# A change to a kernel

A Trainium2 kernel in Tile. Each change is traced through the code before it is run; then its result is given, and at the end why.

## The inputs

From the reference program:

~~~python
kernel_name = 'mk_metaformer_d2_conv_nhwc128_524ca1'
~~~

The reference program's inputs, by name, type and shape:

~~~text
x: float32 [4, 64, 64, 128]
L0_conv_w_qkv: float32 [128, 384]
L0_conv_w_out: float32 [128, 128]
L0_conv_b_out: float32 [128]
L0_ffn_W: float32 [128, 128]
L0_ffn_V: float32 [128, 128]
L0_ffn_gamma: float32 [128]
L0_ffn_beta: float32 [128]
L1_conv_in_proj_w: float32 [512, 128]
L1_conv_conv_w: float32 [256, 1, 3, 3]
L1_conv_conv_b: float32 [256]
L1_conv_x_proj_w: float32 [4, 40, 256]
L1_conv_dt_proj_w: float32 [4, 256, 8]
L1_conv_dt_proj_b: float32 [4, 256]
L1_conv_A_logs: float32 [1024, 16]
L1_conv_Ds: float32 [1024]
L1_conv_norm_g: float32 [256]
L1_conv_norm_b: float32 [256]
L1_conv_out_proj_w: float32 [128, 256]
L1_ffn_gate_w: float32 [64, 128]
L1_ffn_gate_b: float32 [64]
L1_ffn_weight1: float32 [64, 129, 512]
L1_ffn_weight2: float32 [64, 513, 128]
~~~

## The kernel

This version passes the check below. Parts that the changes do not touch are left out, as marked.

~~~python
from contextlib import ExitStack
import concourse.bass as bass
import concourse.tile as tile
from concourse import mybir
from concourse._compat import with_exitstack
from concourse.masks import make_identity
F32 = mybir.dt.float32
AF = mybir.ActivationFunctionType
ALU = mybir.AluOpType
AX = mybir.AxisListType
PSUM = bass.MemoryType.PSUM
DRAM = bass.MemoryType.DRAM
P = 128
B, HW, C = 4, 64, 128
L = HW * HW
CH = 512
NCH = L // CH
RPC = CH // HW
HEADS, DH = 4, 32
D, N, R, K = 256, 16, 8, 4
ND = D // P
NB, BLOCK = 4, 114
DT_ROWS = 0, 96
LP = -(-L // (NB * BLOCK)) * NB * BLOCK
E, HID, TOPK = 64, 512, 8
# ... lines 26 to 29 left out
def chunk(c):
    return slice(c * CH, (c + 1) * CH)
def tokens(t):
    return slice(t * P, (t + 1) * P)
# ... lines 34 to 36 left out
def layer_norm(nc, ps, work, mean_of, x, out, eps):
    n = len(x)
    mean = ps.tile([P, CH], F32, tag="mm", name="ln_mean")
# ... lines 40 to 46 left out
    var = ps.tile([P, CH], F32, tag="mm", name="ln_var")
# ... lines 48 to 50 left out
    nc.scalar.activation(sd, var, AF.Sqrt, bias=eps)
# ... lines 52 to 54 left out
def constant(nc, pool, value, name, shape=(P, 1)):
    t = pool.tile(list(shape), F32, name=name, tag=name)
    nc.vector.memset(t, value)
    return t
# ... lines 59 to 72 left out
def attention_of_small(ctx, tc, a, x1, wx, flag):
    nc = tc.nc
    cst = ctx.enter_context(tc.tile_pool(name="at_c", bufs=1))
    NJ = L // P
    KB = 3
    SB = 3
    ident = cst.tile([P, P], F32, name="ident")
    make_identity(nc, ident)
    mean_of = constant(nc, cst, 1.0 / C, "mean_of", (P, P))
    ones = constant(nc, cst, 1.0, "ones", (P, DH))
    eps6 = constant(nc, cst, 1e-6, "eps6")
    eps5 = constant(nc, cst, 1e-5, "eps5")
# ... lines 85 to 90 left out
    same_head = constant(nc, cst, 0.0, "same_head", (P, P))
# ... lines 92 to 95 left out
    def prepare(b, big, work, ps):
# ... lines 97 to 99 left out
        sums = work.tile([P, 2, NCH], F32, tag="sums", name="sums")
        for c in range(NCH):
# ... lines 102 to 105 left out
            for n, (t, w) in enumerate(((q, wq), (k, wk))):
# ... lines 107 to 114 left out
            for j in range(4):
                nc.tensor.matmul(pt[:, j, :], ln[:, tokens(j)], wv, start=True, stop=True)
# ... lines 117 to 123 left out
        for n, (t, gain, name) in enumerate(((q, 1.0, "q"), (k, 10.0, "k"))):
# ... lines 125 to 130 left out
            kept.append(d)
# ... lines 132 to 134 left out
    def groups_of(b, c, work, q, k, v):
        for t0 in range(0, NJ, KB):
            n = min(KB, NJ - t0)
            w = work.tile([P, KB, HEADS, CH], F32, tag="w", name="w", bufs=3)
            for u in range(0, n * HEADS, SB):
                yield b, c, q, k, v, t0, n, w, range(u, min(u + SB, n * HEADS))
    def attend(stream, work, ps):
        def scores(b, c, q, k, v, t0, n, w, units):
            s = ps.tile([P, SB, CH], F32, tag="s", name="s")
            for j, u in enumerate(units):
                t, i = divmod(u, HEADS)
                rows = slice(DH * i, DH * i + DH)
                nc.tensor.matmul(
                    s[:, j, :], k[rows, tokens(t0 + t)], q[rows, chunk(c)], start=True, stop=True
# ... lines 149 to 152 left out
        def weighted(av, b, c, q, k, v, t0, n, w, units):
            for u in units:
                t, i = divmod(u, HEADS)
                rows = slice(DH * i, DH * i + DH)
                nc.tensor.matmul(
                    av[rows, :],
                    v[:, t0 + t, rows],
# ... lines 160 to 163 left out
        def added(t0, n, w):
            total = work.tile([P, HEADS, CH], F32, tag="total", name="total")
            nc.vector.tensor_add(total, w[:, 0], w[:, 1])
            if n == 3:
                nc.vector.tensor_add(total, total, w[:, 2])
            return t0, n, total
        def counted(den, t0, n, total):
            for i in range(HEADS):
                nc.tensor.matmul(
                    den[DH * i : DH * i + DH, :],
                    ones,
                    total[:, i, :],
# ... lines 176 to 185 left out
        def projected(b, c, o):
# ... lines 187 to 190 left out
            nc.vector.scalar_tensor_tensor(x, s[:, 0, :], bo, x, ALU.add, ALU.add)
            nc.sync.dma_start(x1[b][:, chunk(c)], x)
        ahead = []
        def next_scores():
            group = next(stream, None)
            if group is not None:
                scores(*group)
                ahead.append(group)
        next_scores()
        next_scores()
        sums, quotient, n_groups = [], None, 0
        while ahead:
            group = ahead.pop(0)
            b, c, _, _, _, t0, n, w, units = group
# ... lines 205 to 211 left out
            if units[-1] + 1 == n * HEADS:
                sums.append(added(t0, n, w))
# ... lines 214 to 219 left out
            if quotient is not None and (n_groups == 6 or not ahead):
# ... lines 221 to 226 left out
    ):
        kept = [prepare(b, big, work, ps) for b in range(B)]
        nc.vector.tensor_mul(largest[:, 2, :], largest[:, 0, :], largest[:, 1, :])
        pt = ps.tile([P, CH], F32, tag="qk", name="bound_ps")
# ... lines 231 to 233 left out
        pt = ps.tile([P, CH], F32, tag="qk", name="bound_t_ps")
        nc.tensor.matmul(pt[0:1, :P], bound, ident, start=True, stop=True)
# ... lines 236 to 243 left out
    ):
        def load(b):
            got = []
            for name, d in zip("qkv", kept[b]):
                t = big.tile(list(d.shape), F32, tag=name, name=f"{name}_at_{b}")
                nc.sync.dma_start(t, d)
                got.append(t)
            return got
        def stream():
            ahead = load(0)
            for b in range(B):
# ... lines 255 to 257 left out
                for c in range(NCH):
                    yield from groups_of(b, c, work, *now)
# ... lines 260 to 263 left out
    ):
        for b in range(B):
            for c in range(NCH):
# ... lines 267 to 273 left out
                nc.scalar.copy(t, pt)
                nc.sync.dma_start(wx[b][:, chunk(c)], t)
@with_exitstack
def attention_of_any(ctx, tc, a, x1, wx):
    nc = tc.nc
    cst = ctx.enter_context(tc.tile_pool(name="at_c", bufs=1))
    big = ctx.enter_context(tc.tile_pool(name="at_b", bufs=2))
    work = ctx.enter_context(tc.tile_pool(name="at_w", bufs=2))
    dram = ctx.enter_context(tc.tile_pool(name="at_d", bufs=2, space=DRAM))
    ps = ctx.enter_context(tc.tile_pool(name="at_p", bufs=2, space=PSUM))
    ident = cst.tile([P, P], F32, name="ident")
    make_identity(nc, ident)
    mean_of = constant(nc, cst, 1.0 / C, "mean_of", (P, P))
    eps6 = constant(nc, cst, 1e-6, "eps6")
    eps5 = constant(nc, cst, 1e-5, "eps5")
# ... lines 289 to 294 left out
    NJ = L // P
# ... lines 296 to 302 left out
    def heads(b, p, ln):
# ... lines 304 to 308 left out
        ):
            t = big.tile([P, L], F32, tag=name, name=f"{name}_{b}_{p}")
            sums = work.tile([P, NCH], F32, tag="sums", name="sums")
            for c in range(NCH):
                pt = ps.tile([P, CH], F32, tag="mm", name="qk_ps")
# ... lines 314 to 325 left out
            got.append(t)
# ... lines 327 to 330 left out
    def values(b, p, ln):
        v = big.tile([P, NJ, 2, 2 * DH], F32, tag="v", name=f"v_{b}_{p}", bufs=1)
        nc.gpsimd.memset(v[:, :, :, DH:], 1.0)
        for g in range(NJ // 8):
            pt = ps.tile([P, 8, 2, DH], F32, tag="mm", name="v_ps")
            for j in range(8):
                nc.tensor.matmul(
                    pt[:, j, :, :],
                    ln[:, tokens(8 * g + j)],
                    wv[:, 64 * p : 64 * p + 64],
                    start=True,
                    stop=True,
                )
            nc.vector.tensor_copy(v[:, 8 * g : 8 * g + 8, :, 0:DH], pt)
        return v
    def attend(b, p, x, q, k, v):
        part = work.tile([P, 2, NJ, NCH], F32, tag="part", name="part", bufs=1)
        for t in range(NJ):
            for c in range(NCH):
                s = ps.tile([P, 2, CH], F32, tag="s", name="s_max")
                for i in range(2):
                    nc.tensor.matmul(
                        s[:, i, :],
                        q[i][:, tokens(t)],
# ... lines 355 to 358 left out
                nc.vector.reduce_max(part[:, :, t, c], s, axis=AX.X)
        top = work.tile([P, 2, NJ], F32, tag="top", name="top")
        nc.vector.tensor_reduce(top, part, AX.X, ALU.max, negate=True)
        for i in range(2):
            pt = ps.tile([P, CH], F32, tag="mm", name="top_ps")
            nc.tensor.matmul(pt[:NJ, :P], top[:, i, :], ident, start=True, stop=True)
# ... lines 365 to 372 left out
        for c in range(NCH):
            def weights(t):
                s = ps.tile([P, 2, CH], F32, tag="s", name="s")
                for i in range(2):
                    nc.tensor.matmul(
                        s[:, i, :],
                        k[:, tokens(t)],
# ... lines 380 to 407 left out
            pt = ps.tile([P, CH], F32, tag="mm", name="o_ps")
            nc.tensor.matmul(pt, wo[:, p, :], o, start=True, stop=True)
            if p == 0:
                nc.vector.scalar_tensor_tensor(
                    x[:, chunk(c)], pt, bo, x[:, chunk(c)], ALU.add, ALU.add
# ... lines 413 to 415 left out
    def finish(b, x):
        nc.sync.dma_start(x1[b], x)
        for c in range(NCH):
            ln = work.tile([P, CH], F32, tag="ln_o", name="ln_o", bufs=1)
            layer_norm(nc, ps, work, mean_of, [x[:, chunk(c)]], [ln], eps5)
            pt = ps.tile([P, CH], F32, tag="mm", name="wx_ps")
            nc.tensor.matmul(pt, w_ffn, ln, start=True, stop=True)
            t = work.tile([P, CH], F32, tag="wx_o", name="wx_o", bufs=1)
            nc.scalar.copy(t, pt)
# ... lines 425 to 429 left out
    for n, (b, p) in enumerate(units):
        now = *ahead, values(b, p, ln[b])
# ... lines 432 to 440 left out
def rnn(ctx, tc, a, x1, wx, x2):
    nc = tc.nc
    cst = ctx.enter_context(tc.tile_pool(name="rn_c", bufs=1))
    work = ctx.enter_context(tc.tile_pool(name="rn_w", bufs=2))
    ident = cst.tile([P, P], F32, name="ident")
    make_identity(nc, ident)
    vt = loaded(nc, cst, a["v_ffn"], "v_ffn")
    affine = loaded(nc, cst, a["bn"], "bn")
    eps5 = constant(nc, cst, 1e-5, "eps5")
    half = constant(nc, cst, 0.5, "half")
# ... lines 451 to 461 left out
    nc.scalar.activation(t[:, 0:1], mv[:, 1:2], AF.Sqrt, bias=eps5)
# ... lines 463 to 466 left out
    for b in range(B):
        nc.vector.tensor_scalar(
            z[:, b, :], z[:, b, :], t[:, 2:3], t[:, 4:5], ALU.mult, ALU.add
        )
    moved = cst.tile([P, B * NCH], F32, name="moved")
    with tc.tile_pool(name="rn_p", bufs=2, space=PSUM) as ps:
        pt = ps.tile([P, CH], F32, tag="one", name="guess_ps", bufs=1)
# ... lines 474 to 476 left out
        for c in range(NCH):
            for b in range(B):
                nc.scalar.activation(
# ... lines 480 to 482 left out
                    bias=guess,
                )
            for sweep in range(SWEEPS):
                for b in range(B):
# ... lines 487 to 491 left out
                    if sweep + 1 < SWEEPS:
                        nc.scalar.activation(now, s, AF.Sigmoid)
                        continue
# ... lines 495 to 510 left out
        pt = ps.tile([P, CH], F32, tag="one", name="most_ps", bufs=1)
        nc.tensor.matmul(pt[0:1, :P], most, ident, start=True, stop=True)
# ... lines 513 to 516 left out
    with tc.If(nc.values_load(flag) > 0):
        one_by_one(tc, ident, vt, z, y, x1, x2)
def one_by_one(tc, ident, vt, z, y, x1, x2):
# ... lines 520 to 523 left out
    ):
# ... lines 525 to 527 left out
        for c in range(L // steps):
            pt = ps.tile([P, steps, B], F32, tag="step", name="step")
            nc.tensor.matmul(
                pt,
                ident,
# ... lines 533 to 555 left out
def selective_scan(ctx, tc, a, x2, x3):
    dram = ctx.enter_context(tc.tile_pool(name="ss_d", bufs=1, space=DRAM))
    def stored(name):
        return [
            [dram.tile([P, ND, LP], F32, tag=f"{name}{b}{o}", name=f"{name}_{b}_{o}") for o in "rc"]
            for b in range(B)
        ]
    us, ys = stored("u"), stored("y")
    gates = [
        [dram.tile([P, ND, CH], F32, tag=f"z{b}{c}", name=f"z_{b}_{c}") for c in range(NCH)]
# ... lines 566 to 568 left out
    scans(tc, a, us, ys)
    scan_outputs(tc, a, x2, ys, gates, x3)
@with_exitstack
def scan_inputs(ctx, tc, a, x2, us, gates):
    nc = tc.nc
    cst = ctx.enter_context(tc.tile_pool(name="si_c", bufs=1))
    big = ctx.enter_context(tc.tile_pool(name="si_b", bufs=1))
    work = ctx.enter_context(tc.tile_pool(name="si_w", bufs=2))
    ps = ctx.enter_context(tc.tile_pool(name="si_p", bufs=4, space=PSUM))
    ident = cst.tile([P, P], F32, name="ident")
    make_identity(nc, ident)
    mean_c = constant(nc, cst, 1.0 / C, "mean_c", (P, P))
    eps6 = constant(nc, cst, 1e-6, "eps6")
    w_in = loaded(nc, cst, a["w_in"], "w_in")
    w_conv = loaded(nc, cst, a["w_conv"], "w_conv")
    b_conv = loaded(nc, cst, a["b_conv"], "b_conv")
    zeros = constant(nc, cst, 0.0, "zeros", (P, LP - L))
    taps = [(0, 0)] + [
        (dy, dx) for dy in (-1, 0, 1) for dx in (-1, 0, 1) if (dy, dx) != (0, 0)
    ]
    diag = cst.tile([P, ND, 9, P], F32, name="diag")
    for h in range(ND):
        for n in range(9):
            nc.vector.tensor_scalar_mul(diag[:, h, n, :], ident, w_conv[:, h, n : n + 1])
    for b in range(B):
        ln = big.tile([P, L], F32, tag="ln", name=f"ln_{b}")
        for c in range(NCH):
            x = work.tile([P, CH], F32, tag="x", name="x")
            nc.sync.dma_start(x, x2[b][:, chunk(c)])
            layer_norm(nc, ps, work, mean_c, [x], [ln[:, chunk(c)]], eps6)
        xin = big.tile([P, ND, L], F32, tag="xin", name=f"xin_{b}")
        for c in range(NCH):
            z = work.tile([P, ND, CH], F32, tag="z", name="z")
            for h in range(2 * ND):
                pt = ps.tile([P, CH], F32, tag="mm", name="in_ps")
                nc.tensor.matmul(
                    pt, w_in[:, h * P : (h + 1) * P], ln[:, chunk(c)], start=True, stop=True
                )
                if h < ND:
                    nc.vector.tensor_copy(xin[:, h, chunk(c)], pt)
                else:
                    nc.scalar.activation(z[:, h - ND, :], pt, AF.Silu)
            nc.sync.dma_start(gates[b][c], z)
        for h in range(ND):
            u = big.tile([P, L], F32, tag="u", name=f"u_{b}", bufs=2)
            image = xin[:, h, :].rearrange("p (h w) -> p h w", w=HW)
            for c in range(NCH):
                pt = ps.tile([P, RPC, HW], F32, tag="conv", name="conv_ps")
                for n, (dy, dx) in enumerate(taps):
                    top, end = max(c * RPC, -dy), min((c + 1) * RPC, HW - dy)
                    left, right = max(0, -dx), min(HW, HW - dx)
                    nc.tensor.matmul(
                        pt[:, top - c * RPC : end - c * RPC, left:right],
                        diag[:, h, 3 * (dy + 1) + dx + 1, :],
                        image[:, top + dy : end + dy, left + dx : right + dx],
                        start=n == 0,
                        stop=n == len(taps) - 1,
                    )
                nc.scalar.activation(
                    u[:, chunk(c)],
                    pt.rearrange("p h w -> p (h w)"),
                    AF.Silu,
                    bias=b_conv[:, h : h + 1],
                )
            by_columns = big.tile([P, L], F32, tag="uc", name=f"uc_{b}", bufs=2)
            nc.gpsimd.tensor_copy(
                by_columns.rearrange("p (w h) -> p w h", w=HW),
                u.rearrange("p (h w) -> p w h", w=HW),
            )
            for o, t in enumerate((u, by_columns)):
                nc.sync.dma_start(us[b][o][:, h, :L], t)
                nc.sync.dma_start(us[b][o][:, h, L:], zeros)
@with_exitstack
def scans(ctx, tc, a, us, ys):
    nc = tc.nc
    cst = ctx.enter_context(tc.tile_pool(name="sc_c", bufs=1))
    work = ctx.enter_context(tc.tile_pool(name="sc_w", bufs=2))
    dram = ctx.enter_context(tc.tile_pool(name="sc_d", bufs=4, space=DRAM))
    ps = ctx.enter_context(tc.tile_pool(name="sc_p", bufs=2, space=PSUM))
    T, W, NS, Q = BLOCK, NB * BLOCK, 4, N // 4
# ... lines 649 to 655 stand in the diff
    make_identity(nc, ident)
    ident32 = cst.tile([P, 32], F32, name="ident32")
    fold = cst.tile([P, HALF], F32, name="fold")
    for i in range(4):
        rows = slice(32 * i, 32 * i + 32)
        nc.vector.tensor_copy(ident32[rows], ident[rows, rows])
    for i in range(2):
        rows = slice(HALF * i, HALF * i + HALF)
        nc.vector.tensor_copy(fold[rows], ident[rows, rows])
    w_x = loaded(nc, cst, a["w_x"], "w_x")
    w_dt = cst.tile([P, K, P], F32, name="w_dt")
    one = cst.tile([P, 1], F32, name="one")
    nc.vector.reduce_sum(one, ident[:, R : R + 1 + DT_ROWS[1] : DT_ROWS[1]], axis=AX.X)
    for h, row in enumerate(DT_ROWS):
        nc.sync.dma_start(w_dt[row : row + R + 1], a["w_dt"][:, :, h * P : (h + 1) * P])
    ds = loaded(nc, cst, a["ds"], "ds")
    na = loaded(nc, cst, a["a_logs"], "a_logs")
    nc.scalar.activation(na, na, AF.Exp)
    nc.vector.tensor_scalar_mul(na, na, -1.0)
    skip = cst.tile([P, ND], F32, name="skip")
    nc.vector.reduce_sum(skip, ds.rearrange("p k h -> p h k"), axis=AX.X)
# ... lines 677 to 688 stand in the diff
        return bass.AP(
            ring.tensor,
            rows_ap.offset,
            [rows_ap.ap[0], [rest[1] - first, 2], [rest[0] - first, 2], [1, T]],
        )
    class Window:
        def __init__(self, b, k, w):
            self.b, self.k, self.w = b, k, w
            self.tokens = slice(w * W, w * W + W)
            self.back = k >= 2
            self.first = w == (NW - 1 if self.back else 0)
            self.blocks = list(range(NB))[:: -1 if self.back else 1]
            self.data = slice(0, T) if self.back else slice(1, 1 + T)
            self.into = T if self.back else 0
            self.outof = 0 if self.back else T
        def order(self, ap):
            return backwards(ap) if self.back else ap
    quarters = [0, 32, 64, T - 32]
    def split(of, to):
        of = of.rearrange("p (i t) -> p i t", i=NB)
        return (
            (of[:, :, :96].rearrange("p i (s t) -> p s i t", t=32), to[:, :3]),
            (of[:, :, T - 32 :], to[:, 3]),
# ... lines 712 to 727 stand in the diff
        nc.sync.dma_start(
            v.c_rows.rearrange("i n t -> n i t"),
            xd[64 : 64 + N].rearrange("n (i t) -> n i t", i=NB),
        )
        yield 1
# ... lines 733 to 799 stand in the diff
            self.c_at = nth // ND % C_RING * NB * 4 * T
        def load(self):
            if self.h:
                return
            v = self.v
            to = c_ring[:, self.c_at : self.c_at + NB * 4 * T]
            nc.sync.dma_start(
                to.rearrange("p (i t) -> p i t", i=NB),
                v.c_rows[:, 4 * self.q : 4 * self.q + 4, :]
                .rearrange("(o i) n t -> o i (n t)", o=1)
                .to_broadcast([P, NB, 4 * T]),
            )
        def decay(self, which):
            v = self.v
            for n in which:
                at = 4 * self.q + n
                nc.scalar.activation(
                    window_of(decays, slice(0, P), self, n, 1),
                    v.dt[:, self.h].rearrange("p (j i t) -> p j i t", j=2, i=2),
                    AF.Exp,
                    scale=na[:, v.k, self.h, at : at + 1],
                )
        def carry(self):
            return self.v.carry[:, self.h, self.q, :]
    class Tile:
        def __init__(self, p):
            self.p = p
            self.lanes = {}
        def add(self, g, nth):
            self.lanes[g.lane] = (g, nth, g.v.blocks[nth])
            self.back = g.v.back
        def columns(self, at=0):
            low, high = min(self.lanes), max(self.lanes)
# ... lines 833 to 838 stand in the diff
                    bank = self.db[:, SKIP + lane * LANE :][:, :LANE]
                    at = g.v.data.start + quarter
                    nc.tensor.matmul(
                        bank.rearrange("p (n t) -> p n t", n=4)[:, :, at : at + 32],
                        g.v.dtu[rows, g.h, s, :],
# ... lines 844 to 849 stand in the diff
            return of[:, columns].rearrange("p (n t) -> p n t", t=T + 1)[:, :, at]
        def slot(self, ring, shift=0):
            at = lane_of(ring, self.p, 0) + shift
            return ring[:, at : at + 2 * LANE]
        def carry_in(self, before):
            lanes = [lane for lane, (_, nth, _) in self.lanes.items() if nth]
            if lanes:
                v = self.lanes[lanes[0]][0].v
                nc.vector.tensor_copy(
                    self.edge(self.db[:, SKIP:], lanes, v.into),
                    self.edge(before.slot(states), lanes, v.outof),
                )
            for lane, (g, nth, _) in self.lanes.items():
                if nth == 0:
                    begin(g.v)
                    nc.vector.tensor_copy(
                        self.edge(self.db[:, SKIP:], [lane], g.v.into), g.carry()
                    )
        def scan(self):
            order = backwards if self.back else (lambda ap: ap)
            nc.vector.tensor_tensor_scan(
                order(self.slot(states)[:, self.columns()]),
                order(self.slot(decays, 1 if self.back else 0)[:, self.columns()]),
                order(self.db[:, self.columns(SKIP)]),
                0.0,
                ALU.mult,
                ALU.add,
            )
# ... lines 878 to 884 stand in the diff
            data = next(iter(self.lanes.values()))[0].v.data
            at = [g.c_at + i * 4 * T for _, (g, _, i) in sorted(self.lanes.items())]
            first = c_ring[:, at[0] :]
            c = bass.AP(
                c_ring.tensor,
# ... lines 890 to 902 stand in the diff
                for h in range(ND):
                    nc.tensor.matmul(
                        v.y[HALF * h : HALF * h + HALF, r, :W],
                        skips[rows, h, :],
                        v.u[rows, h, :],
                        start=True,
                        stop=False,
                    )
        for r in range(2):
            rows = slice(HALF * r, HALF * r + HALF)
            for h, g in enumerate(pair):
# ... lines 914 to 934 stand in the diff
            first, nth = len(tiles), 0
            for w in list(range(NW))[:: -1 if k >= 2 else 1]:
                v = Window(b, k, w)
                todo.append(v)
                for q in range(Q):
                    for h in range(ND):
                        g = Group(v, h, q, h, first + 2 * nth, len(groups))
                        nth += 1
                        groups.append(g)
                        tiles += [Tile(p) for p in range(len(tiles), g.start + NB)]
                        for j in range(NB):
# ... lines 946 to 952 stand in the diff
        before = todo[todo.index(v) - 1]
        if v.first:
            v.carry = work.tile([P, ND, Q, 4], F32, tag="carry", name="carry")
            nc.vector.memset(v.carry, 0.0)
# ... lines 957 to 966 stand in the diff
                made[v] = True
            return wait or 0
        def start(v):
            v.steps = project(v)
            v.wait = forward(v)
            running.append(v)
        def projections():
            for v in list(running):
                v.wait -= 1
                if v.wait <= 0:
                    v.wait = forward(v)
                if made[v]:
                    running.remove(v)
        def decay(p, which):
            g = by_start.get(p)
            if g is not None:
# ... lines 983 to 988 stand in the diff
                if g is not None and g.h == 1:
                    sum_of([by_start[g.start - 2], g], n)
        def finished(p):
# ... lines 992 to 998 stand in the diff
                tiles[p + 1].fill()
            if p in range(len(tiles)):
                tiles[p].scan()
            if p + 1 in range(len(tiles)):
                tiles[p + 1].carry_in(tiles[p] if p >= 0 else None)
# ... lines 1004 to 1015 stand in the diff
    nc = tc.nc
    cst = ctx.enter_context(tc.tile_pool(name="so_c", bufs=1))
    work = ctx.enter_context(tc.tile_pool(name="so_w", bufs=2))
    ps = ctx.enter_context(tc.tile_pool(name="so_p", bufs=3, space=PSUM))
    mean_d = constant(nc, cst, 1.0 / D, "mean_d", (P, P))
    eps5 = constant(nc, cst, 1e-5, "eps5")
    norm = loaded(nc, cst, a["norm"], "norm")
    w_out = loaded(nc, cst, a["w_out"], "w_out")
    for b in range(B):
        by_columns = work.tile([P, ND, L], F32, tag="yc", name=f"yc_{b}")
        nc.sync.dma_start(by_columns, ys[b][1][:, :, :L])
        other = by_columns.rearrange("p d (w h) -> p d h w", w=HW)
        for c in range(NCH):
            y = work.tile([P, ND, CH], F32, tag="y", name="y")
            nc.sync.dma_start(y, ys[b][0][:, :, chunk(c)])
            for h in range(ND):
                rows = y[:, h].rearrange("p (h w) -> p h w", w=HW)
                nc.vector.tensor_add(rows, rows, other[:, h, c * RPC : (c + 1) * RPC, :])
            t = work.tile([P, ND, CH], F32, tag="t", name="ln_y")
            layer_norm(
                nc, ps, work, mean_d, [y[:, h] for h in range(ND)], [t[:, h] for h in range(ND)], eps5
            )
            z = work.tile([P, ND, CH], F32, tag="z", name="z_back")
            nc.sync.dma_start(z, gates[b][c])
            for h in range(ND):
                nc.vector.tensor_scalar(
                    t[:, h, :], t[:, h, :], norm[:, 0, h : h + 1], norm[:, 1, h : h + 1],
                    ALU.mult, ALU.add,
                )
            nc.vector.tensor_mul(t, t, z)
            pt = ps.tile([P, CH], F32, tag="out", name="out_ps")
            for h in range(ND):
                nc.tensor.matmul(
                    pt, w_out[:, h, :], t[:, h, :], start=h == 0, stop=h == ND - 1
                )
            x = work.tile([P, CH], F32, tag="x", name="x_back")
            nc.sync.dma_start(x, x2[b][:, chunk(c)])
            nc.vector.tensor_add(x, x, pt)
            nc.sync.dma_start(x3[b][:, chunk(c)], x)
@with_exitstack
def experts(ctx, tc, a, x3, out):
    nc = tc.nc
    cst = ctx.enter_context(tc.tile_pool(name="ex_c", bufs=1))
    big = ctx.enter_context(tc.tile_pool(name="ex_b", bufs=1))
    work = ctx.enter_context(tc.tile_pool(name="ex_w", bufs=2))
    ps = ctx.enter_context(tc.tile_pool(name="ex_p", bufs=2, space=PSUM))
    ident = cst.tile([P, P], F32, name="ident")
    make_identity(nc, ident)
    mean_of = constant(nc, cst, 1.0 / C, "mean_of", (P, P))
    eps5 = constant(nc, cst, 1e-5, "eps5")
    w_gate = loaded(nc, cst, a["w_gate"], "w_gate")
    b_gate = loaded(nc, cst, a["b_gate"], "b_gate")
    b1 = loaded(nc, cst, a["b1"], "b1")
    b2 = loaded(nc, cst, a["b2"], "b2")
    pooled = cst.tile([P, E, B], F32, name="pooled")
    xs, chosen = [], []
    for pair in range(B // 2):
        lns = []
        logits = big.tile([P, L], F32, tag="logits", name="logits")
        for i in range(2):
            b = 2 * pair + i
            x = big.tile([P, L], F32, tag=f"x{b}", name=f"x_{b}")
            nc.sync.dma_start(x, x3[b])
            xs.append(x)
            ln = big.tile([P, L], F32, tag=f"ln{i}", name=f"ln_{b}")
            lns.append(ln)
            rows = slice(E * i, E * i + E)
            for c in range(NCH):
                layer_norm(nc, ps, work, mean_of, [x[:, chunk(c)]], [ln[:, chunk(c)]], eps5)
                pt = ps.tile([P, CH], F32, tag="mm", name="gate_ps")
                nc.tensor.matmul(pt[rows], w_gate, ln[:, chunk(c)], start=True, stop=True)
                nc.vector.tensor_scalar_add(logits[rows, chunk(c)], pt[rows], b_gate[rows])
        t = work.tile([P, 3], F32, tag="sm", name="sm")
        nc.vector.tensor_reduce(t[:, 0:1], logits, AX.X, ALU.max, negate=True)
        nc.scalar.activation(logits, logits, AF.Exp, bias=t[:, 0:1], accum_out=t[:, 1:2])
        nc.vector.reciprocal(t[:, 2:3], t[:, 1:2])
        nc.vector.tensor_scalar_mul(logits, logits, t[:, 2:3])
        top = work.tile([P, TOPK], F32, tag="top", name="top")
        nc.vector.max(top, logits)
        kept = big.tile([P, L], F32, tag=f"kept{pair}", name=f"kept_{pair}")
        nc.vector.match_replace(kept, top, logits, 0.0)
        nc.vector.tensor_sub(kept, logits, kept)
        chosen.append(kept)
        for i in range(2):
            b = 2 * pair + i
            rows = slice(E * i, E * i + E)
            acc = ps.tile([P, E], F32, tag="acc", name="pool_ps")
            for g in range(L // CH):
                pl = ps.tile([P, 4, P], F32, tag="mm", name="ln_t_ps")
                pw = ps.tile([P, 4, E], F32, tag="mw", name="kept_t_ps")
                for j in range(4):
                    nc.tensor.matmul(
                        pl[:, j, :], lns[i][:, tokens(4 * g + j)], ident, start=True, stop=True
                    )
                for j in range(4):
                    nc.tensor.matmul(
                        pw[:, j, :],
                        kept[rows, tokens(4 * g + j)],
                        ident[rows, rows],
# ... lines 1115 to 1118 left out
                nc.scalar.copy(sl, pl)
# ... lines 1120 to 1130 left out
    for e0 in range(0, E, half):
        pt = ps.tile([P, half, NHC, B], F32, tag="mm", name="h_ps")
# ... lines 1133 to 1144 left out
        part = hidden[:, e0 : e0 + half]
        bias = b1[:, e0 : e0 + half, :].rearrange("p e (n o) -> p e n o", o=1)
        nc.vector.tensor_add(part, pt, bias.to_broadcast([P, half, NHC, B]))
        nc.scalar.activation(part, part, AF.Gelu)
    pt = ps.tile([P, E, B], F32, tag="mm", name="e_ps")
# ... lines 1150 to 1165 left out
    bias = b2.rearrange("p (e o) -> p e o", o=1)
    nc.vector.tensor_add(
        outs.rearrange("p b e -> p e b"), pt, bias.to_broadcast([P, E, B])
    )
    for pair in range(B // 2):
        pt = ps.tile([P, P], F32, tag="mw", name="outs_t_ps")
        nc.tensor.matmul(
            pt,
            outs[:, 2 * pair : 2 * pair + 2, :].rearrange("p b e -> p (b e)"),
            ident,
# ... lines 1176 to 1180 left out
        for i in range(2):
            b = 2 * pair + i
            rows = slice(E * i, E * i + E)
            for c in range(NCH):
                po = ps.tile([P, CH], F32, tag="mm", name="scatter_ps")
                nc.tensor.matmul(
                    po, by_expert[rows], chosen[pair][rows, chunk(c)], start=True, stop=True
# ... lines 1188 to 1191 left out
def model(tc, a, out):
    with tc.tile_pool(name="between", bufs=1, space=DRAM) as pool:
        def images(name):
            return [
                pool.tile([P, L], F32, tag=f"{name}{b}", name=f"{name}_{b}") for b in range(B)
# ... lines 1197 to 1202 left out
def laid_out(i):
# ... lines 1204 to 1207 left out
    def each_head(w):
        pair = heads_of(w)
        out = np.zeros((C, 2, 2, P), w.dtype)
# ... lines 1211 to 1213 left out
    def apart(w):
        out = np.zeros((K, P, D), w.dtype)
        out[:, 32 : 32 + N], out[:, 64 : 64 + N] = w[:, R : R + N], w[:, R + N :]
        for row in DT_ROWS:
            out[:, row : row + R] = w[:, :R]
        return out
    def turned(w):
        return w.reshape(*w.shape[:-1], 2, 2, P // 2).swapaxes(-3, -2).reshape(*w.shape)
# ... lines 1222 to 1225 left out
    arrays = {
        "x": i["x"].reshape(B * L, C).T,
# ... lines 1228 to 1235 left out
        "w_ffn": i["L0_ffn_W"].T,
        "v_ffn": i["L0_ffn_V"].T,
        "bn": np.stack([i["L0_ffn_gamma"], i["L0_ffn_beta"]], axis=1),
        "w_in": np.concatenate([ip[:D].T, turned(ip[D:].T)], axis=1),
        "w_conv": cw.reshape(ND, P, 9).transpose(1, 0, 2),
        "b_conv": i["L1_conv_conv_b"].reshape(ND, P).T,
        "w_x": apart(i["L1_conv_x_proj_w"]).reshape(K, P, ND, P).transpose(3, 2, 0, 1),
        "w_dt": np.concatenate(
            [i["L1_conv_dt_proj_w"].transpose(2, 0, 1), i["L1_conv_dt_proj_b"][None]], axis=0
        ),
        "a_logs": i["L1_conv_A_logs"].reshape(K, ND, P, N).transpose(2, 0, 1, 3),
        "ds": i["L1_conv_Ds"].reshape(K, ND, P).transpose(2, 0, 1),
        "norm": turned(np.stack([i["L1_conv_norm_g"], i["L1_conv_norm_b"]]))
        .reshape(2, ND, P)
        .transpose(2, 0, 1),
        "w_out": turned(i["L1_conv_out_proj_w"]).reshape(C, ND, P).transpose(2, 1, 0),
        "w_gate": i["L1_ffn_gate_w"].T,
# ... lines 1253 to 1256 left out
        "b2": w2[:, HID, :].T,
    }
    return {k: np.ascontiguousarray(v) for k, v in arrays.items()}
def kernel(**inputs):
# ... lines 1261 to 1274 left out
    return np.ascontiguousarray(got.T).reshape(B, HW, HW, C)
~~~

## The check

Each version is built for the chip and then run in the instruction-level simulator with its race detector on. The run must end, and the outputs must be finite and agree with the reference within bounds. A version can fail by a data race, a semaphore race, a deadlock, NaN or inf, wrong values, a read of memory that it has not written, or a refusal by the build. The simulator fills memory that was never written with NaN and refuses most reads of bytes that still belong to an earlier tile. Tile gives a tile its slot at its first write; tiles of one tag take their slots in the order in which the code first writes them, while other ready work may be reordered; a deadlock over slots is found when the kernel is built.

## Change 1, to the kernel above

~~~diff
--- before.py
+++ after.py
@@ -649,7 +649,8 @@
     NW = LP // W
     HALF = P // 2
     LANE = 4 * (T + 1)
-    RING, H_RING, C_RING = 8, 14, 3
+    RINGS = 8, 4, 14
+    C_RING = 3
     LEAD = 4
     SKIP = CH - LANE
     ident = cst.tile([P, P], F32, name="ident")
@@ -677,12 +678,15 @@
     skips = cst.tile([P, ND, HALF], F32, name="skips")
     for h in range(ND):
         nc.vector.tensor_scalar_mul(skips[:, h], fold, skip[:, h : h + 1])
-    decays = cst.tile([P, RING * 2 * LANE + 1], F32, name="decays")
+    decays = cst.tile([P, RINGS[0] * 2 * LANE + 1], F32, name="decays")
     nc.vector.memset(decays, 0.0)
-    states = cst.tile([P, H_RING * 2 * LANE], F32, name="states")
+    states = cst.tile([P, RINGS[1] * 2 * LANE], F32, name="states")
+    products = cst.tile([P, RINGS[2] * 2 * LANE], F32, name="products")
+    slots = {id(ring): n for ring, n in zip((decays, states, products), RINGS)}
+    zeros = constant(nc, cst, 0.0, "zeros", (P, P))
     c_ring = cst.tile([P, C_RING * NB * 4 * T], F32, name="c_ring")
     def lane_of(ring, p, lane):
-        return (2 * (p % (RING if ring is decays else H_RING)) + lane) * LANE
+        return (2 * (p % slots[id(ring)]) + lane) * LANE
     def window_of(ring, rows, g, n, at):
         first, *rest = (lane_of(ring, g.start + i, g.lane) for i in g.v.blocks)
         rows_ap = ring[rows, first + n * (T + 1) + at :]
@@ -712,16 +716,16 @@
         )
     def project(v):
         k = v.k
-        yield 2
+        yield 1
         v.u = work.tile([P, ND, W], F32, tag="u", name="u", bufs=3)
         nc.sync.dma_start(v.u, us[v.b][k % 2][:, :, v.tokens])
-        yield 3
+        yield 2
         x_ps = ps.tile([P, CH], F32, tag="mm0", name="x_ps", bufs=1)
         for h in range(ND):
             nc.tensor.matmul(
                 x_ps[:, :W], w_x[:, h, k, :], v.u[:, h, :], start=h == 0, stop=h == ND - 1
             )
-        yield 2
+            yield 1
         xd = work.tile([P, W], F32, tag="xd", name="xd", bufs=1)
         nc.scalar.activation(xd, x_ps[:, :W], AF.Identity, bias=one)
         v.c_rows = dram.tile([NB, N, T], F32, tag="c", name="c_rows")
@@ -733,67 +737,75 @@
         b_rows = work.tile([32 + N, NS, NB, 32], F32, tag="b_rows", name="b_rows")
         for of, to in split(xd[32 : 32 + N], b_rows[32:]):
             nc.scalar.copy(to, of)
-        yield 3
-        dts = []
+        yield 5
+        pts = []
         for h, row in enumerate(DT_ROWS):
             rows = slice(row, row + R + 1)
-            pt = ps.tile([P, CH], F32, tag=f"mm{h}", name="dt_ps", bufs=1)
-            nc.tensor.matmul(pt[:, :W], w_dt[rows, k, :], xd[rows], start=True, stop=True)
-            dts.append(pt)
+            pt = ps.tile([P, CH], F32, tag=f"mm{h}", name="dt_ps", bufs=1)[:, :W]
+            nc.tensor.matmul(pt, w_dt[rows, k, :], xd[rows], start=True, stop=True)
+            pts.append(pt)
         yield 1
         e_dtu = work.tile([P, ND * NS * P], F32, tag="e", name="e_dtu", bufs=1)
         e = e_dtu[:, : ND * W].rearrange("p (h t) -> p h t", h=ND)
-        for h, pt in enumerate(dts):
-            nc.scalar.activation(e[:, h], pt[:, :W], AF.Abs)
-        yield 1
+        v.dt = work.tile([P, ND, W], F32, tag="dt", name="dt")
+        for to, func in ((e, AF.Abs), (v.dt, AF.Relu)):
+            for h in range(ND):
+                nc.scalar.activation(to[:, h], pts[h], func)
+            yield 1
         if v is todo[0]:
             nc.scalar.preload_act_table_set("natural_log_exp_and_others")
         nc.scalar.activation(e, e, AF.Exp, scale=-1.0)
-        small = work.tile([P, ND, W], F32, tag="small", name="small", bufs=1)
-        nc.scalar.activation(small, e, AF.Copy, scale=-0.5, bias=1.0)
+        yield 1
+        log = work.tile([P, ND, W], F32, tag="log", name="log", bufs=1)
+        nc.scalar.activation(log, e, AF.Copy, scale=-0.5, bias=1.0)
+        yield 1
         for h in range(ND):
+            nc.scalar.activation(pts[h], e[:, h], AF.Ln, bias=1.0)
+        for h in range(ND):
+            nc.gpsimd.tensor_mul(log[:, h], log[:, h], e[:, h])
             yield 1
-            nc.gpsimd.tensor_mul(small[:, h], small[:, h], e[:, h])
-        yield 2
-        nc.scalar.activation(e, e, AF.Ln, bias=1.0)
-        v.dt = work.tile([P, ND, W], F32, tag="dt", name="dt")
-        for h in range(ND + 1):
+        for h in range(ND):
+            nc.vector.tensor_max(log[:, h], pts[h], log[:, h])
             yield 1
-            if h < ND:
-                nc.vector.tensor_max(small[:, h], small[:, h], e[:, h])
-            if h:
-                nc.vector.scalar_tensor_tensor(
-                    v.dt[:, h - 1], dts[h - 1][:, :W], 0.0, small[:, h - 1], ALU.max, ALU.add
-                )
+            nc.gpsimd.tensor_add(v.dt[:, h], v.dt[:, h], log[:, h])
+        yield 1
         dtu = e_dtu.rearrange("p (h s i t) -> p h s i t", h=ND, s=NS, i=NB)
-        for h in range(ND):
+        v.dtu = work.tile([P, ND, NS, P], F32, tag="dtu_t", name="dtu_t")
+        v.b_diag = work.tile([P, NS, N, 32], F32, tag="b_diag", name="b_diag")
+        b_ps = ps.tile([P, NS, N], F32, tag="mm0", name="b_ps", bufs=1)
+        def times_u(h):
             for (dt, to), (u, _) in zip(split(v.dt[:, h], dtu[:, h]), split(v.u[:, h], dtu[:, h])):
                 nc.gpsimd.tensor_mul(to, dt, u)
-            yield 1
-        v.dtu = work.tile([P, ND, NS, P], F32, tag="dtu_t", name="dtu_t")
-        for h in range(ND):
+        def turned(h):
             pt = ps.tile([P, NS, P], F32, tag="mm1", name="dtu_ps", bufs=1)
             for i in range(NS):
                 part = dtu[:, h, i].rearrange("p i t -> p (i t)")
                 nc.tensor.transpose(pt[:, i, :], part, ident)
-            if h:
-                b_ps = ps.tile([P, NS, N], F32, tag="mm0", name="b_ps", bufs=1)
-                for i in range(NS):
-                    part = b_rows[32 : 32 + N, i].rearrange("n i t -> n (i t)")
-                    nc.tensor.transpose(b_ps[:, i, :], part, ident[32 : 32 + N, 32 : 32 + N])
-            yield 1
-            nc.scalar.copy(v.dtu[:, h], pt)
-            if not h:
-                yield 1
-        v.b_diag = work.tile([P, NS, N, 32], F32, tag="b_diag", name="b_diag")
-        for i in range(NS):
+            return pt
+        def diagonal(i):
             nc.vector.tensor_mul(
                 v.b_diag[:, i],
                 b_ps[:, i].rearrange("p (n o) -> p n o", o=1).to_broadcast([P, N, 32]),
                 ident32.rearrange("p (o t) -> p o t", o=1).to_broadcast([P, N, 32]),
             )
-            if i == 1:
-                yield 1
+        times_u(0)
+        yield 1
+        times_u(1)
+        for i in range(NS):
+            part = b_rows[32 : 32 + N, i].rearrange("n i t -> n (i t)")
+            nc.tensor.transpose(b_ps[:, i, :], part, ident[32 : 32 + N, 32 : 32 + N])
+        yield 1
+        pt = turned(0)
+        diagonal(0)
+        yield 1
+        nc.scalar.copy(v.dtu[:, 0], pt)
+        yield 1
+        pt = turned(1)
+        diagonal(1)
+        diagonal(2)
+        yield 1
+        nc.scalar.copy(v.dtu[:, 1], pt)
+        diagonal(3)
     class Group:
         def __init__(self, v, h, q, lane, start, nth):
             self.v, self.h, self.q, self.lane, self.start = v, h, q, lane, start
@@ -833,6 +845,8 @@
             return slice(at + low * LANE, at + (high + 1) * LANE)
         def fill(self):
             self.db = ps.tile([P, 2 * CH], F32, tag="db", name="db")
+            y = summed[-1]
+            idle = 1 if {i % 2 for _, _, i in self.lanes.values()} == {0} else 2
             for s, quarter in enumerate(quarters):
                 for lane, (g, _, i) in self.lanes.items():
                     rows = slice(32 * i, 32 * i + 32)
@@ -844,6 +858,11 @@
                         g.v.b_diag[rows, s, 4 * g.q : 4 * g.q + 4, :],
                         start=True,
                         stop=True,
+                    )
+                if y is not None:
+                    rows = slice(32 * idle, 32 * idle + 32)
+                    nc.tensor.matmul(
+                        y[:, idle // 2, :P], zeros[rows], zeros[rows], start=False, stop=False
                     )
         def edge(self, of, lanes, at):
             columns = slice(min(lanes) * LANE, (max(lanes) + 1) * LANE)
@@ -878,7 +897,7 @@
         def carry_out(self):
             for lane, (g, nth, _) in self.lanes.items():
                 if nth == NB - 1:
-                    nc.gpsimd.tensor_copy(
+                    nc.scalar.copy(
                         g.carry(), self.edge(self.slot(states), [lane], g.v.outof)
                     )
         def times_c(self):
@@ -890,13 +909,18 @@
                 first.offset,
                 [first.ap[0], [at[-1] - at[0] or T, len(at)], [T, 4], [1, T]],
             )
-            h = self.slot(states)[:, self.columns()]
-            h = h.rearrange("p (l n t) -> p l n t", n=4, t=T + 1)[:, :, :, data]
-            nc.gpsimd.tensor_mul(h, h, c)
+            h, to = (
+                self.slot(ring)[:, self.columns()]
+                .rearrange("p (l n t) -> p l n t", n=4, t=T + 1)[:, :, :, data]
+                for ring in (states, products)
+            )
+            nc.gpsimd.tensor_mul(to, h, c)
+    summed = [None]
     def sum_of(pair, n):
         v, q = pair[0].v, pair[0].q
         if q == 0 and n == 0:
             v.y = ps.tile([P, 2, CH], F32, tag="y", name="y", bufs=1)
+            summed.append(v.y)
         if q == 0 and n == 0 and v.k == 0:
             for r in range(2):
                 rows = slice(HALF * r, HALF * r + HALF)
@@ -914,21 +938,20 @@
                 nc.tensor.matmul(
                     v.y[HALF * h : HALF * h + HALF, r, :W],
                     ident[rows, rows],
-                    window_of(states, rows, g, n, v.data.start),
+                    window_of(products, rows, g, n, v.data.start),
                     start=q == 0 and n == 0 and v.k > 0,
                     stop=q == Q - 1 and n == 3,
                 )
+        if n == 3:
+            summed.append(v.y if q < Q - 1 else None)
     def finish(v):
-        if v.first and not v.back:
-            v.total = work.tile([P, ND, LP], F32, tag="total", name="total", bufs=1)
+        to = ys[v.b][v.k % 2][:, :, v.tokens]
+        if v.k < 2:
+            v.sum = work.tile([P, ND, W], F32, tag="sum", name="sum")
+            nc.scalar.copy(v.sum, v.y[:, :, :W])
         else:
-            v.total = todo[todo.index(v) - 1].total
-        to, y = v.total[:, :, v.tokens], v.y[:, :, :W]
-        if v.k < 2:
-            nc.scalar.copy(to, y)
-        else:
-            nc.vector.tensor_add(to, to, y)
-            nc.sync.dma_start(ys[v.b][v.k % 2][:, :, v.tokens], to)
+            nc.vector.tensor_add(v.sum, v.sum, v.y[:, :, :W])
+        nc.sync.dma_start(to, v.sum)
     todo, groups, tiles = [], [], []
     for b in range(B):
         for k in (0, 2, 1, 3):
@@ -946,7 +969,7 @@
                             tiles[g.start + j].add(g, j)
     by_start = {g.start: g for g in groups}
     by_end = {g.start + NB - 1: g for g in groups}
-    first_of = {groups[i * ND * Q].start: v for i, v in enumerate(todo)}
+    by_first = {groups[i * ND * Q].start: v for i, v in enumerate(todo)}
     def begin(v):
         if hasattr(v, "carry"):
             return
@@ -957,10 +980,11 @@
         else:
             v.carry = before.carry
     with tc.manual_schedule():
-        BEFORE = 28
+        BEFORE = 30
         running = []
         made = {v: False for v in todo}
-        starts = [g.start for g in groups[:: ND * Q]]
+        firsts = [g.start for g in groups[:: ND * Q] if g.v.first][1:]
+        pauses = [start - 12 + i for start in firsts for i in range(2)]
         def forward(v):
             wait = next(v.steps, None)
             if wait is None:
@@ -983,6 +1007,11 @@
                 if 0 in which:
                     g.load()
                 g.decay(which)
+        def before(p):
+            v = by_first.get(p - 12)
+            if v is not None and v.back:
+                v.sum = work.tile([P, ND, W], F32, tag="sum", name="sum")
+                nc.sync.dma_start(v.sum, ys[v.b][v.k % 2][:, :, v.tokens])
         def sums(p):
             for n in range(4):
                 g = by_end.get(p - 3 - n)
@@ -992,7 +1021,6 @@
             g = by_end.get(p - 7)
             if g is not None and g.h == 1 and g.q == Q - 1:
                 finish(g.v)
-        after = 0
         for p in range(-BEFORE, len(tiles) + 8):
             finished(p)
             if p + 1 in range(len(tiles)):
@@ -1004,12 +1032,15 @@
             if p in range(len(tiles)):
                 tiles[p].carry_out()
                 tiles[p].times_c()
+            before(p)
             sums(p)
             decay(p + LEAD, (0, 1))
             decay(p + LEAD - 1, (2, 3))
-            while after < len(todo) and starts[after] - BEFORE <= p:
-                start(todo[after])
-                after += 1
+            if p in pauses:
+                continue
+            if (turn := p + BEFORE - 2 * sum(p >= pause for pause in pauses[1::2])) % 16 == 0:
+                if turn // 16 < len(todo):
+                    start(todo[turn // 16])
             projections()
 @with_exitstack
 def scan_outputs(ctx, tc, a, x2, ys, gates, x3):
~~~

### Trace

1. The hunks, in order.
- Rings: `RINGS = 8, 4, 14`; `states` shrinks to 4 slots, new `products` (14 slots), new `zeros` [128,128]; `lane_of` looks up by `id(ring)`.
- `project`: new yields; `Relu` into `v.dt`, `Ln` into PSUM `pts[h]` (tags `mm0`, `mm1`), tag `log`; `b_ps`, `dtu_ps` and `b_diag` work reordered.
- `fill`: one zero matmul per quarter into `y[:, idle // 2, :P]`.
- `carry_out` moves to ScalarE; `times_c` writes `products`.
- `sum_of` reads `products` and keeps `summed`.
- `finish`: `total` replaced by tag `sum` and a round trip through `ys`.
- Schedule: `BEFORE = 30`, `pauses`, `before(p)`, start by `turn`.

2. Constants. T=114, W=456, LP=4104, NW=9, LANE=460. A window has 8 groups two tiles apart, 16 positions. A direction has 72 groups, the last starting at 142, so 146 tiles; window j of direction d starts at S=146d+16j.

3. Does `turn` start every window once? p=-30 gives turn 0. Pauses for d=1 are 134 and 135. Window 9 (S=146) starts at p=114, window 10 (S=162) at p=130, window 11 (S=178) at p=148 with turn 148+30-2=176. p=133 gives 163 and p=136 gives 164, so no turn is skipped or repeated. For d=15, p=146·15-32=2158 gives 2158+30-28=2160=16·135, the right window. Each projection has 30 active positions.

4. Projection timeline. `start` runs to the first yield and `projections()` decrements in the same p, so offsets from p0 are: `u` load +0, `x_ps` +2,+3, `xd` +4, `b_rows` +5, dt matmuls +10, Abs +11, Relu +12, Exp +13, Copy +14, Ln +15, `tensor_max` +17,+18, last `tensor_add` +19, `times_u` +20,+21, `b_ps` +21, `turned(0)` +22, copy +23, `turned(1)` +24, end +25 = S-5. The first `decay` is at S-4 and the first `fill` at S-1, both after the producers.

5. Can single-slot tags deadlock with the next projection at +16?
- `mm0`: `x_ps` +2..+4, dt +10..+17, next `x_ps` +18..+20, `b_ps` first written +21, last read +25, next dt +26. The `tile()` call at +20 takes no slot.
- `mm1`: dt +10..+18, `dtu_ps` +22..+23 and +24..+25, next dt +26.
- `e`: +11..+24, next +27. `xd`: +4..+10, next +20. `log`: +14..+19, next +30.
A pause halts both running projections alike, so the offsets hold. No interval overlaps.

6. Multi-slot tags. `dt` (2): last `decay` read at S+11, rewritten two windows on at S+14. At a boundary S=112 reads until 123 against a write at 126, and S=128 until 139 against 144. `dtu_t` and `b_diag` (2): last `fill` at S+16, rewritten at S+25 and S+24. `u` (3): last read at S+8 by the skip matmuls, rewritten at S+18. `b_rows` (2): read +21, rewritten +37. Each slot is free in time.

7. Softplus values and operands. Before: max(x,0) + max(e(1-e/2), ln(1+e)). Now `v.dt` gets Relu(x), `log` gets (1-0.5e)·e, `pts[h]` gets Ln(e+1) at +15 after its Abs and Relu reads, then `tensor_max` and `tensor_add`: the same sum. ScalarE writes fp32 into PSUM, a 4-byte dtype. `tensor_max(log[:, h], pts[h], log[:, h])` has one PSUM input. The GpSimd instructions touch only `log`, `e`, `v.dt`, all SBUF. `dtu` overwrites `e` at +20, after the last read of `e` at +16.

8. Are the rings long enough? `states` slot p is written by `scan` at p and read at p by `carry_in`, `carry_out` and `times_c`; `window_of` no longer reads it, so 4 slots suffice. For `products`, a pair starting at s covers tiles s..s+5 and is read at s+8..s+11; slot s is rewritten at s+14. `window_of` needs each pair of slots not to straddle the wrap: starts are even and 14 is even. It reads T columns from `v.data.start`, exactly the `data` columns that `times_c` writes, so the unwritten edge column of `products` is never read. `carry_out` is an SBUF-to-SBUF copy, legal on ScalarE.

9. Does the zero matmul meet an unwritten or finished `y`? For a last pair ending at e: fill at p=e+6 still sees the old `y`, then `sums` issues n=3 with `stop` and appends `None`. At e+7 `finished` reads `y`, fill sees `None`, and `sums` allocates the new `y`. That call writes both banks, partitions 0-63 and 64-127, columns :456, with `start=True` (skip matmuls for k=0, n=0 matmuls otherwise). From e+8 the zero matmul has `start=False` on columns :128 whose bits are set, and adds 0·0. `zeros` is memset by `constant`. The sums are unchanged and never written after `stop`.

10. Can it collide in a bank? The Trainium skill, "PSUM — Partial Sum Buffer", warns that different row tiles must not write one bank at once. A tile's lanes hold blocks {0,2} or {1,3}, giving `idle` 1 or 2. `idle=1` uses rows 32-63 into bank 0, whose other writers use rows 0-63 (r=0). `idle=2` uses rows 64-95 into bank 1, whose other writers use rows 64-127 (r=1). The Trainium skill, "TensorE: Matmul & The Clock Gate", says weight loads overlap running matmuls only where row groups differ, and that matmuls start and end in program order. Each bank's writers share a row group and all 128 columns are spanned by the zero matmul, so they are not disjoint tiles. The matmuls of `fill` that can run beside it, on rows i, write `db`, other banks.

11. Round trip through `ys`. The back direction starts with w=8, the window the forward one stores last: group start 142, end 145, `finish` at p=152. `before` loads it at 146+12=158, later in program order, on the same DRAM tile, so the load depends on the store's completion and not on queue order. A back window holds `sum` from S+12 to `finish` at S+24; the next load is at S+28, with two slots. `before(p)` precedes the `continue`, so a pause cannot skip it. Forward windows copy, back windows add: the value equals the old `total`.

12. Space. Added per partition: `products` 51,520 B, `zeros` 512 B, `sum` 7,296 B; removed: `states` 36,800 B, `total` 32,832 B. Net about -10 KB. PSUM stays at 1+1+4+2 = 8 banks.

13. Weighing. No step leads to a fault. The riskiest new access is the zero matmul into the open accumulation in `y`; it is closed by `summed.append(v.y if q < Q - 1 else None)` for lifetime and by the pairing of `idle` with bank `idle // 2` for collisions. The next is the single-slot hand-over of `mm0`, closed by `b_ps` being first written at +21. The version is expected to pass; if not, a bank conflict on `y` is the likeliest form.

Verdict before the run: it passes the check (chance of passing: 77 in 100).

### Result

The version passed the check. It also gave the right result on a Trainium2 chip.

## Why change 1 passed

A near version failed with a data race:

~~~text
PsumBankConflict: PSUM bank conflict (core 0): PE WRITE(y_54362) and the earlier PE WRITE(y_54362) both use PSUM bank 6, partitions 0-31, and nothing orders them: the earlier instruction is PE instruction #11201 and engine PE is only synchronized with PE instructions through #11174. PSUM collision: two Tensor Engine matmuls from different row tiles (stationary operands at SBUF partitions 32 and 0, tiling mode 32x128) write the same PSUM bank quadrant (partitions 0-127 and 0-127) without ordering. The PE array runs different row tiles of one tiling mode concurrently; on trn2 this is NRT error 1004 (PSUM_COLLISION) at 4 or more fp32 columns per matmul and silently wrong sums at 1-2 columns.
[cut]
~~~

From that version to this one:

~~~diff
--- before.py
+++ after.py
@@ -847,6 +847,5 @@
             self.db = ps.tile([P, 2 * CH], F32, tag="db", name="db")
             y = summed[-1]
-            taken = {i for _, _, i in self.lanes.values()}
-            free = [i for i in range(NB) if y is not None and not (i in taken or i ^ 2 in taken)]
+            idle = 1 if {i % 2 for _, _, i in self.lanes.values()} == {0} else 2
             for s, quarter in enumerate(quarters):
                 for lane, (g, _, i) in self.lanes.items():
@@ -861,8 +860,8 @@
                         stop=True,
                     )
-                for i in free:
-                    rows = slice(32 * i, 32 * i + 32)
+                if y is not None:
+                    rows = slice(32 * idle, 32 * idle + 32)
                     nc.tensor.matmul(
-                        y[:, i // 2, :T], zeros[rows], zeros[rows, :T], start=False, stop=False
+                        y[:, idle // 2, :P], zeros[rows], zeros[rows], start=False, stop=False
                     )
         def edge(self, of, lanes, at):
~~~

The riskiest place is the zero matmul in `fill`, written into the open `y`. The deciding rule is in the message and in the Trainium skill, "PSUM — Partial Sum Buffer", which agree: different row tiles of one tiling mode must not write one bank quadrant unordered.

In the near version, `free` is [1, 3] for tiles holding even blocks and [0, 2] for odd ones, and the output is `y[:, i // 2, :T]`. The first bank of `y` therefore gets a 32-row matmul from partition 32 in one tile and from partition 0 in the next. That matches "SBUF partitions 32 and 0, tiling mode 32x128"; PSUM bank 6 is likely `y[:, 0]`. The second bank has the same mix, with partitions 96 and 64.

In the passing version `idle` is only 1 or 2. With `y[:, idle // 2, :P]`, the first bank gets its 32-row matmuls from partition 32 alone and the second from partition 64 alone.

The other writers, in `sum_of`, use 64 rows and 64 columns, and bank `r` is always written from `slice(HALF * r, HALF * r + HALF)`, one row tile per bank. `summed.append(v.y if q < Q - 1 else None)` keeps the zero matmul out of a finished `y`. The chip run gave the right result.

The trace in hindsight. Steps 10 and 13 decided it: they tied each `idle` value to one bank. Step 10 compared the zero matmul with the `sum_of` writers by shared row groups. It did not compare the zero matmuls of successive tiles, the pair that likely broke the near version; its one-to-one pairing covers that pair.

One statement in step 10 is false: "lanes hold blocks {0,2} or {1,3}". The first two and last two of a direction's 146 tiles hold one block; `idle` goes by parity, so the mapping stands. Step 9's "At e+7" for the new `y` holds only inside a direction: at a change of direction the next window starts two positions later, so `sum_of` allocates the new `y` at e+9. `summed[-1]` stays `None` until then, so the conclusion is unharmed.

Step 11 assumed that Tile orders the load from `ys` after the store. The pass with the race detector on settles that doubt for the simulator, and the build settles the slot hand-overs of step 5.

To carry over. When a change adds matmuls with fewer than 128 rows into a shared PSUM tile, list for each bank the start partition of every stationary operand of one tiling mode, across successive loop trips as well as within one. Within one tiling mode, each bank quadrant needs a single row tile unless something orders the writes.
